# A change to a kernel

A Trainium2 kernel in Tile for eight cores. Each change is traced through the code before it is run; then its result is given, and at the end why.

## The inputs

From the reference program:

~~~python
kernel_name = 'mk_prb_d1_jaxref_r8_1e1753'
~~~

The reference program's inputs, by name, type and shape, before any split over the cores:

~~~text
L0_attn_X: bfloat16 [2, 2048, 128]
L0_attn_Wq: bfloat16 [4, 128, 128]
L0_attn_Wk: bfloat16 [4, 128, 128]
L0_attn_Wv: bfloat16 [4, 128, 128]
L0_attn_Wg: bfloat16 [4, 128, 128]
L0_attn_Wo: bfloat16 [4, 128, 128]
L0_attn_W1: bfloat16 [4, 128, 256]
L0_attn_W2: bfloat16 [4, 256, 128]
L0_attn_ln_scale: bfloat16 [128]
L0_attn_ln_bias: bfloat16 [128]
L0_attn_gn_scale: bfloat16 [4, 128]
L0_attn_gn_bias: bfloat16 [4, 128]
L0_ffn_wg: bfloat16 [128, 8]
L0_ffn_W1: bfloat16 [8, 128, 512]
L0_ffn_b1: bfloat16 [8, 512]
L0_ffn_W2: bfloat16 [8, 512, 128]
L0_ffn_b2: bfloat16 [8, 128]
~~~

## The kernel

This version passes the check below.

~~~python
from contextlib import nullcontext
import numpy as np
import ml_dtypes
from concourse import mybir
import concourse.bass as bass
F32 = mybir.dt.float32
F16 = mybir.dt.float16
I32 = mybir.dt.int32
BF = mybir.dt.bfloat16
ALU = mybir.AluOpType
ACT = mybir.ActivationFunctionType
AX = mybir.AxisListType
L, D, F, H, DH = 4, 128, 256, 8, 16
E, FE = 8, 512
EPS = 1e-5
CAP = int(4096 / 8 * 1.25) + 1
SLOTS = 128
NB, U = 4, 2
NU = NB // U
MAGIC = float(0x5F3759DF)
def input_shard_spec():
    return {"L0_attn_X": ("core_a", ("core_b", "hbm"), None)}
def _tables():
    f32 = np.float32
    gam = (1.0 - np.exp(np.linspace(np.log(1 / 32), np.log(1 / 64), H, dtype=f32))).astype(np.float64)
    t = np.arange(512, dtype=np.float64)
    gq = np.exp((t[:, None] - 256) * np.log(gam)[None, :])
    gk = np.exp(-(t[:, None] - 256) * np.log(gam)[None, :])
    inv = (1.0 / 10000.0 ** (np.arange(0, DH, 2, dtype=f32) / DH)).astype(f32)
    rot = np.zeros((8, 128, 2, 2, NB, 128), f32)
    for c in range(8):
        pos = (np.arange(512) + 512 * (c % 4)).astype(f32)
        ang = (pos[:, None] * inv[None, :]).astype(f32)
        cs, sn = np.cos(ang), np.sin(ang)
        cc = np.repeat(cs, 2, axis=1)
        sg = np.stack([-sn, sn], axis=-1).reshape(512, DH)
        for i, (g, s) in enumerate(((gq, 1.0), (gk, -1.0))):
            tc_ = (g[:, :, None] * cc[:, None, :]).reshape(NB, 128, D)
            ts_ = (g[:, :, None] * s * sg[:, None, :]).reshape(NB, 128, D)
            rot[c, :, i, 0] = tc_.transpose(1, 0, 2)
            rot[c, :, i, 1] = ts_.transpose(1, 0, 2)
    cb = np.zeros((128, 5, 128), f32)
    cb[:, 0] = np.eye(128)
    cb[:, 1] = np.triu(np.ones((128, 128)))
    hh = np.arange(128) // DH
    cb[:, 2] = hh[:, None] == hh[None, :]
    cb[:, 3] = 1.0
    pp, qq = np.arange(128), np.arange(32)
    for i in range(4):
        cb[:, 4, 32 * i:32 * i + 32] = pp[:, None] == 4 * qq[None, :] + i
    cf = np.zeros((8, 128, 80), f32)
    for c in range(8):
        for r in range(8):
            if r // 4 == c // 4 and r < c:
                cf[c, :, r] = (gam ** (512.0 * (c - r)))[hh]
            if r < c:
                cf[c, :, 8 + r] = 1.0
        cf[c, :, 16] = (hh % 2) == 0
        cf[c, :, 17] = (hh % 2) == 1
        cf[c, :, 18:26] = 8 - np.arange(8)
        cf[c, :, 26:34] = np.arange(128)[:, None] + 128 * np.arange(8)[None, :]
        cf[c, :, 34:42] = 128 * np.arange(8)
        cf[c, :, 48:80] = (hh % 2)[:, None] == (np.arange(32) // DH)[None, :]
    dwt = np.zeros((8, 128, 8, 128), f32)
    for c in range(8):
        for r in range(8):
            dwt[c, :, r] = np.diag(cf[c, :, r])
    sel = np.zeros((8, 8, 128), f32)
    for e in range(8):
        sel[e, e] = 1.0
    bf = ml_dtypes.bfloat16
    return rot.astype(bf), cb.astype(bf), cf, sel.astype(bf), dwt.astype(bf)
def kernel(tc, ins, outs):
    nc = tc.nc
    out = outs[0]
    rot_np, cb_np, cf_np, sel_np, dw_np = _tables()
    rot_d = nc.inline_tensor(rot_np, name="rot_tab")
    cb_d = nc.inline_tensor(cb_np, name="cb_tab")
    cf_d = nc.inline_tensor(cf_np, name="cf_tab")
    sel_d = nc.inline_tensor(sel_np, name="sel_tab")
    dw_d = nc.inline_tensor(dw_np, name="dw_tab")
    I = {k[3:]: v for k, v in ins.items()}
    V, A, P, T, S = nc.vector, nc.scalar, nc.gpsimd, nc.tensor, nc.sync
    grp = [list(range(8))]
    with tc.sbuf_pool(name="const", bufs=1) as cp, tc.sbuf_pool(name="work", bufs=2) as wp, \
            tc.psum_pool(name="px", bufs=1) as px, tc.psum_pool(name="pw", bufs=4) as pw:
        def bank(dt=F32):
            return pw.tile([128, 512 if dt == F32 else 1024], dt, tag="w", name="w")
        def mm(o, lhsT, rhs, start, stop=True):
            return T.matmul(o, lhsT=lhsT, rhs=rhs, start=start, stop=stop, skip_group_check=True)
        x = cp.tile([128, NB, D], BF, name="x")
        S.dma_start(out=x[:], in_=I["attn_X"][0].rearrange("(j p) d -> p j d", p=128))
        cb = cp.tile([128, 5, 128], BF, name="cb")
        vecb = cp.tile([128, 2 + 2 * L], BF, name="vecb")
        wqkv = cp.tile([128, L, 384], BF, name="wqkv")
        wg = cp.tile([128, L, D], BF, name="wg")
        wo = cp.tile([128, L, D], BF, name="wo")
        w1 = cp.tile([128, L, F], BF, name="w1")
        w2 = cp.tile([128, L, 2, D], BF, name="w2")
        rot = cp.tile([128, 2, 2, NB, 128], BF, name="rot")
        cf = cp.tile([128, 80], F32, name="cf")
        wgm = cp.tile([128, E], BF, name="wgm")
        sel = cp.tile([8, E, 128], BF, name="sel")
        b1r = cp.tile([E, FE], BF, name="b1r")
        b2r = cp.tile([E, D], BF, name="b2r")
        w1m = cp.tile([128, E, FE], BF, name="w1m")
        w2m = cp.tile([128, E, 4, D], BF, name="w2m")
        pid = S.partition_id()
        def ld(eng, dst, src):
            eng.dma_start(out=dst, in_=src)
        def ld_l(eng, dst, name, ls):
            eng.dma_start(out=dst, in_=I["attn_" + name][ls].rearrange("l d f -> d l f"))
        dw = cp.tile([128, 8, 128], BF, name="dw")
        l0, l1 = slice(0, 1), slice(1, L)
        ld(A, cb[:], cb_d[:, :, :])
        for i in range(2):
            ld(A, vecb[:, i:i + 1], I["attn_ln_" + ("scale", "bias")[i]][:].rearrange("(p o) -> p o", o=1))
        ld_l(A, wqkv[:, l0, 128:256], "Wk", l0)
        ld_l(S, wqkv[:, l0, 256:384], "Wv", l0)
        ld_l(S, wqkv[:, l0, 0:128], "Wq", l0)
        for i in (1, 0):
            ld(S, rot[:, i], rot_d[bass.ds(pid, 1), :, i].rearrange("o p s j f -> p (o s) j f"))
        ld(S, cf[:], cf_d[bass.ds(pid, 1), :, :].rearrange("o p f -> p (o f)"))
        ld_l(S, wg[:, l0], "Wg", l0)
        ld_l(S, wo[:, l0], "Wo", l0)
        for i in range(2):
            ld(S, vecb[:, 2 + i * L:2 + L + i * L], I["attn_gn_" + ("scale", "bias")[i]][:, :].rearrange("l p -> p l"))
        ld(S, dw[:], dw_d[bass.ds(pid, 1)].rearrange("o p r f -> p (o r) f"))
        ld_l(S, w1[:, l0], "W1", l0)
        ld(S, w2[:, l0], I["attn_W2"][l0].rearrange("l (c p) d -> p l c d", c=2))
        ld(S, wgm[:], I["ffn_wg"][:, :])
        for i, n in ((2, "Wv"), (1, "Wk"), (0, "Wq")):
            ld_l(S, wqkv[:, l1, 128 * i:128 * i + 128], n, l1)
        ld_l(S, wg[:, l1], "Wg", l1)
        ld_l(S, wo[:, l1], "Wo", l1)
        def late_loads(after):
            with tc.issue_after(after.ins):
                ld_l(A, w1[:, l1], "W1", l1)
                ld(A, w2[:, l1], I["attn_W2"][l1].rearrange("l (c p) d -> p l c d", c=2))
                ld(A, sel[:], sel_d[:, :, :])
                ld(A, b1r[:], I["ffn_b1"][:, :])
                ld(A, b2r[:], I["ffn_b2"][:, :])
                for g in range(2):
                    es = slice(4 * g, 4 * g + 4)
                    ld(A, w1m[:, es], I["ffn_W1"][es].rearrange("e d f -> d e f"))
                for g in range(2):
                    es = slice(4 * g, 4 * g + 4)
                    ld(A, w2m[:, es], I["ffn_W2"][es].rearrange("e (c p) d -> p e c d", c=4))
        ident, tri, bdm, ones, perm = (cb[:, i] for i in range(5))
        wtab, prior, par, keyc, pcol, e128 = (cf[:, a:b] for a, b in ((0, 8), (8, 16), (16, 18), (18, 26), (26, 34), (34, 42)))
        par32 = cf[:, 48:80]
        nhalf = cp.tile([128, NB], F32, name="nhalf")
        V.memset(nhalf[:], -0.5)
        zz = cp.tile([128, 256], BF, name="zz")
        V.memset(zz[:], 0.0)
        warm = cp.tile([128, 1], F32, name="warm")
        A.activation(warm[:], nhalf[:, 0:1], ACT.Gelu_apprx_tanh)
        st = cp.tile([128, NB, 6], F32, name="st0")
        mv = cp.tile([128, NB, 2], F32, name="mv0")
        for j in range(NB):
            V.bn_stats(st[:, j], x[:, j])
        for j in range(NB):
            V.bn_aggr(mv[:, j], st[:, j])
        ve = cp.tile([128, NB], F32, name="ve0")
        r0 = cp.tile([128, NB], F32, name="r0")
        v01 = cp.tile([128, NB], F32, name="v01")
        r01 = cp.tile([128, NB], F32, name="r01")
        V.tensor_scalar(v01[:], mv[:, :, 1], 1.0 + EPS, EPS * EPS, ALU.mult, ALU.add)
        for u in range(NU):
            js = slice(U * u, U * u + U)
            P.tensor_tensor(r01[:, js], v01[:, js], nhalf[:, js], ALU.pow)
        V.tensor_scalar(ve[:], mv[:, :, 1], EPS, None, ALU.add)
        pow0 = P.tensor_tensor(r0[:], ve[:], nhalf[:], ALU.pow)
        xh0 = cp.tile([128, NB, D], BF, name="xh0")
        for j in range(NB):
            xh_last = V.tensor_scalar(xh0[:, j], x[:, j], mv[:, j, 0:1], r01[:, j:j + 1], ALU.subtract, ALU.mult)
        vec = cp.tile([128, 2 + 2 * L], F32, name="vec")
        lns, lnb = vec[:, 0:1], vec[:, 1:2]
        V.tensor_copy(vec[:, 0:2], vecb[:, 0:2])
        iota_i = cp.tile([128, E * SLOTS], I32, name="iota_i")
        iota = cp.tile([128, E * SLOTS], F16, name="iota")
        wv = wqkv[:, :, 256:384].rearrange("p l (h v) -> p l h v", h=H)
        vm = cp.tile([128, L, H], F32, name="vm")
        wos = cp.tile([128, L, 2, D], BF, name="wos")
        wsum = cp.tile([128, L, 2], F32, name="wsum")
        wrow = cp.tile([128, L, 4], BF, name="wrow")
        w2s = cp.tile([128, L, 2], F32, name="w2s")
        wot = cp.tile([128, L, 2, D], F32, name="wot")
        def prep_v(l):
            V.tensor_reduce(vm[:, l], wv[:, l], axis=AX.X, op=ALU.add)
            V.tensor_scalar(vm[:, l], vm[:, l], 1.0 / DH, None, ALU.mult)
            V.tensor_tensor(wv[:, l], wv[:, l], vm[:, l].unsqueeze(2).to_broadcast([128, H, DH]), ALU.subtract)
        def prep_o(l):
            for k in range(2):
                V.tensor_scalar(wot[:, l, k], wo[:, l], vec[:, 2 + k * L + l:3 + k * L + l], 0.0, ALU.mult, ALU.add, accum_out=wsum[:, l, k:k + 1])
            V.tensor_scalar(wsum[:, l], wsum[:, l], 1.0 / D, None, ALU.mult)
            V.tensor_tensor(wos[:, l], wot[:, l], wsum[:, l].unsqueeze(2).to_broadcast([128, 2, D]), ALU.subtract)
            V.tensor_copy(wrow[:, l, 0:2], wsum[:, l])
            if l < L - 1:
                V.tensor_reduce(w2s[:, l], w2[:, l], axis=AX.X, op=ALU.add)
                V.tensor_scalar(w2s[:, l], w2s[:, l], 1.0 / D, None, ALU.mult)
                V.tensor_tensor(w2[:, l], w2[:, l], w2s[:, l].unsqueeze(2).to_broadcast([128, 2, D]), ALU.subtract)
                V.tensor_copy(wrow[:, l, 2:4], w2s[:, l])
        xres = [px.tile([128, U, D], F32, name=f"xres{u}") for u in range(NU)]
        bb = [px.tile([128, 512], F32, name=f"bb{u}") for u in range(NU)]
        for u in range(NU):
            mm(xres[u][:].rearrange("p j d -> p (j d)"), zz[:, 0:128], zz[:], True)
        xn = cp.tile([128, NB, D], BF, name="xn")
        def residual_init():
            for j in range(NB):
                V.tensor_scalar(xres[j // U][:, j % U], x[:, j], mv[:, j, 0:1], r0[:, j:j + 1], ALU.subtract, ALU.mult)
                A.activation(xn[:, j], xres[j // U][:, j % U], ACT.Copy)
        keep = {}
        def rms(u):
            X = xres[u]
            ss = wp.tile([128, 3], F32, name="ss", bufs=4)
            s6 = wp.tile([128, 6], F32, name="s6", bufs=4)
            sj = wp.tile([128, D], BF, name="sj")
            A.activation(sj[:], X[:, 1], ACT.Square, scale=float(D) ** -0.5, accum_out=ss[:, 2:3])
            V.bn_stats(s6[:], X[:, 0])
            V.bn_aggr(ss[:, 0:2], s6[:])
            v1 = wp.tile([128, U], F32, name="v1", bufs=4)
            V.tensor_scalar(v1[:], ss[:, 1:3], EPS, None, ALU.add)
            rr = wp.tile([128, U], F32, name="rr", bufs=4)
            P.tensor_tensor(rr[:], v1[:], nhalf[:, 0:U], ALU.pow)
            xh = wp.tile([128, U, D], BF, name="xh", bufs=3)
            V.tensor_tensor(xh[:], X[:], rr[:].unsqueeze(2).to_broadcast([128, U, D]), ALU.mult)
            return xh
        def transposed(xh, tp):
            tb = tp.bitcast(BF)
            for i in range(U):
                T.transpose(tb[:, 128 * i:128 * i + 128], xh[:, i], ident)
            xT_ = wp.tile([128, U * 128], BF, name="lnT", bufs=4)
            A.activation(xT_[:], tb[:, 0:U * 128], ACT.Identity, bias=lnb, scale=lns)
            return xT_
        def stage_a1(l, u):
            js = slice(U * u, U * u + U)
            W = U * 128
            xh = xh0[:, js] if l == 0 else rms(u)
            tq = bank()
            lnT = transposed(xh, tq[:, 256:384])
            kv = bb[u][:].rearrange("p (j f) -> p j f", j=U)
            qkv = wp.tile([128, U, 384], BF, name="qkv", bufs=4)
            for i in range(U):
                mm(kv[:, i], lnT[:, 128 * i:128 * i + 128], wqkv[:, l, 128:384], True)
            A.activation(qkv[:, :, 128:256], kv[:, :, 0:128], ACT.Copy)
            A.activation(qkv[:, :, 256:384], kv[:, :, 128:256], ACT.Copy)
            for i in range(U):
                mm(tq[:, 128 * i:128 * i + 128], lnT[:, 128 * i:128 * i + 128], wqkv[:, l, 0:128], True)
            A.activation(qkv[:, :, 0:128], tq[:, 0:W].rearrange("p (j f) -> p j f", j=U), ACT.Copy)
            rq = []
            for i, eng in ((1, V), (0, P)):
                ra = wp.tile([128, U, 128], BF, name=f"ra{i}", bufs=3)
                rb = wp.tile([128, U, 128], BF, name=f"rb{i}", bufs=3)
                src = qkv[:, :, 128 * i:128 * i + 128]
                eng.tensor_tensor(ra[:], src, rot[:, i, 0, js], ALU.mult)
                eng.tensor_tensor(rb[:].rearrange("p j (a s) -> p (j a) s", s=2), src.rearrange("p j (a s) -> p j a s", s=2)[:, :, :, ::-1],
                                  rot[:, i, 1, js].rearrange("p j (a s) -> p (j a) s", s=2), ALU.mult)
                rq.append((ra, rb))
            keep[l, u] = dict(lnT=lnT, qkv=qkv, rk=rq[0], rq=rq[1])
        def state_end(l):
            sp = bank()
            keep[l, "sp"] = sp
            for g in range(4):
                rows = slice(32 * g, 32 * g + 32)
                for i in range(NB):
                    kk = keep[l, i // U]
                    for a in range(2):
                        mm(sp[rows, 384:416], kk["rk"][a][:, i % U, rows], kk["qkv"][:, i % U, 256 + 32 * g:288 + 32 * g], i == 0 and a == 0, i == NB - 1 and a == 1)
            se_ = wp.tile([128, 32], BF, name="se_")
            V.tensor_tensor(se_[:], sp[:, 384:416], par32, ALU.mult)
            keep[l, "se"] = se_
        def state_prefix(l):
            sp = keep[l, "sp"]
            sm = wp.tile([128, NB - 1, 128], BF, name="sm", bufs=2)
            for b in range(NB - 1):
                for i in range(b + 1):
                    kk = keep[l, i // U]
                    for a in range(2):
                        mm(sp[:, 128 * b:128 * b + 128], kk["rk"][a][:, i % U], kk["qkv"][:, i % U, 256:384], i == 0 and a == 0, i == b and a == 1)
            V.tensor_tensor(sm[:], sp[:, 0:384].rearrange("p (b f) -> p b f", b=NB - 1), bdm.unsqueeze(1).to_broadcast([128, NB - 1, 128]), ALU.mult)
            keep[l, "sm"] = sm
        def exchange(l):
            ev = cp.tile([128, 8, 32], BF, name=f"ev{l}")
            se_ = keep[l, "se"]
            with tc.collective(replica_groups=grp, shared_outs=[ev[:]], sems=1) as cc:
                (recv,) = cc.sems
                inc = cc.remote_dma_broadcast_einops(ev[:], se_[:], remote_sem=recv, repeat="R p f -> S p R f")
                cc.wait_inc(recv, inc, acquire=[ev[:]])
            keep[l, "ev"] = ev
        def stage_a2(l, u):
            k = keep[l, u]
            W = U * 128
            qtp = bank()
            for c, r in ((W, k["rk"]), (0, k["rq"])):
                for i in range(U):
                    for a in range(2):
                        mm(qtp[:, c + 128 * i:c + 128 * i + 128], r[a][:, i], ident, a == 0, a == 1)
            qT = wp.tile([128, W], BF, name="qT", bufs=3)
            kT = wp.tile([128, 2, W], BF, name="kT", bufs=3)
            A.activation(kT[:, 0], qtp[:, W:2 * W], ACT.Copy, scale=par[:, 0:1])
            V.tensor_scalar(kT[:, 1], qtp[:, W:2 * W], par[:, 1:2], None, ALU.mult)
            A.activation(qT[:], qtp[:, 0:W], ACT.Copy)
            k["qT"] = qT
            ams = []
            for g in range(4):
                at = bank()
                rows = slice(32 * g, 32 * g + 32)
                for i in range(U):
                    for e in range(2):
                        c = 256 * i + 128 * e
                        mm(at[:, c:c + 128], kT[rows, e, 128 * i:128 * i + 128], qT[rows, 128 * i:128 * i + 128], True)
                am = wp.tile([128, 2 * U, 128], BF, name=f"am{g}", bufs=2)
                if g % 2 == 0:
                    V.tensor_tensor(am[:], at[:].rearrange("p (a n) -> p a n", n=128), tri.unsqueeze(1).to_broadcast([128, 2 * U, 128]), ALU.mult)
                else:
                    ar = wp.tile([128, 2 * U, 128], BF, name=f"ar{g}", bufs=2)
                    keep["a0"] = A.activation(ar[:], at[:].rearrange("p (a n) -> p a n", n=128), ACT.Copy)
                    P.affine_select(am[:], ar[:], pattern=[[0, 2 * U], [1, 128]], compare_op=ALU.is_ge, fill=0.0, base=0, channel_multiplier=-1)
                ams.append(am)
            gp = bank()
            mm(gp[:, 0:W], wg[:, l], k["lnT"][:], True)
            th = wp.tile([128, W], BF, name="th")
            A.activation(th[:], gp[:, 0:W], ACT.Tanh, scale=0.5)
            gT = wp.tile([128, W], BF, name="gT", bufs=4)
            V.scalar_tensor_tensor(gT[:], th[:], 1.0, gp[:, 0:W], ALU.add, ALU.mult)
            k["gT"] = gT
            y = bb[u]
            sm = keep[l, "sm"]
            first = True
            for i in range(U):
                j = U * u + i
                if j > 0:
                    mm(y[:, 128 * i:128 * i + 128], qT[:, 128 * i:128 * i + 128], sm[:, j - 1], first, False)
                    first = False
                for h in range(H):
                    mm(y[:, 128 * i + 16 * h:128 * i + 16 * h + 16], ams[h // 2][:, 2 * i + h % 2], k["qkv"][:, i, 256 + 16 * h:272 + 16 * h], first, False)
                    first = False
        def cross_state(l):
            ev = keep[l, "ev"]
            s0p = bank()
            for r in range(8):
                mm(s0p[:, 0:32], dw[:, r], ev[:, r], r == 0, r == 7)
            s0 = wp.tile([128, 128], BF, name="s0")
            V.tensor_tensor(s0[:].rearrange("p (g f) -> p g f", g=4), s0p[:, 0:32].unsqueeze(1).to_broadcast([128, 4, 32]), bdm.rearrange("p (g f) -> p g f", g=4), ALU.mult)
            keep[l, "s0"] = s0
        def stage_b(l, u, after):
            k = keep[l, u]
            y, qT, gT, s0 = bb[u], k["qT"], k["gT"], keep[l, "s0"]
            W = U * 128
            X = xres[u]
            for i in range(U):
                sl = slice(128 * i, 128 * i + 128)
                mm(y[:, sl], qT[:, sl], s0[:], False)
            sq = wp.tile([128, W], F32, name="sq")
            A.activation(sq[:], y[:, 0:W], ACT.Square)
            G = U * H
            gv = wp.tile([128, G], F32, name="gv")
            gr = V.tensor_reduce(gv[:], sq[:].rearrange("p (a v) -> p a v", v=DH), axis=AX.X, op=ALU.add)
            keep.setdefault("gv0", gr)
            V.tensor_scalar(gv[:], gv[:], 1.0 / DH, EPS, ALU.mult, ALU.add)
            gy = wp.tile([128, G], F32, name="gy")
            gt = wp.tile([128, G], F32, name="gt")
            V.tensor_scalar(gy[:].bitcast(I32), gv[:].bitcast(I32), -0.5, MAGIC, ALU.mult, ALU.add)
            for _ in range(2):
                V.tensor_tensor(gt[:], gy[:], gy[:], ALU.mult)
                V.scalar_tensor_tensor(gt[:], gt[:], -0.5, gv[:], ALU.mult, ALU.mult)
                V.scalar_tensor_tensor(gy[:], gt[:], 1.5, gy[:], ALU.add, ALU.mult)
            yn = wp.tile([128, W], BF, name="yn")
            V.tensor_tensor(yn[:].rearrange("p (a v) -> p a v", v=DH), y[:, 0:W].rearrange("p (a v) -> p a v", v=DH), gy[:].unsqueeze(2).to_broadcast([128, G, DH]), ALU.mult)
            ytp = y[:, 256:384].bitcast(BF)
            for i in range(U):
                T.transpose(ytp[:, 128 * i:128 * i + 128], yn[:, 128 * i:128 * i + 128], ident)
            yg = wp.tile([128, W], BF, name="yg")
            V.tensor_tensor(yg[:], ytp[:, 0:W], gT[:], ALU.mult)
            for i in range(U):
                sl = slice(128 * i, 128 * i + 128)
                mm(X[:, i], gT[:, sl], wos[:, l, 1], False, False)
                mm(X[:, i], yg[:, sl], wos[:, l, 0], False)
            if l == L - 1:
                for i in range(U):
                    sl = slice(128 * i, 128 * i + 128)
                    mm(y[:, i:i + 1], gT[:, sl], wrow[:, l, 1:2], i == 0, False)
                    mm(y[:, i:i + 1], yg[:, sl], wrow[:, l, 0:1], False)
                V.tensor_tensor(mean[u][:], mean[u][:], y[:, 0:U], ALU.add)
                js = slice(U * u, U * u + U)
                V.tensor_tensor(base[:, js], base[:, js], mean[u][:].unsqueeze(2).to_broadcast([128, U, D]), ALU.add)
            lnT = transposed(rms(u), y[:, 384:512])
            for c in range(2):
                mm(y[:, W * c:W * c + W], w1[:, l, 128 * c:128 * c + 128], lnT[:], True)
            hT = wp.tile([128, 2, W], BF, name="hT", bufs=3)
            with tc.issue_after(after.ins) if after else nullcontext():
                h_inst = A.activation(hT[:].rearrange("p c w -> p (c w)"), y[:, 0:2 * W], ACT.Gelu_apprx_tanh)
            for i in range(U):
                for c in range(2):
                    mm(X[:, i], hT[:, c, 128 * i:128 * i + 128], w2[:, l, c], False, c == 1)
            for i in range(U if l < L - 1 else 0):
                sl = slice(128 * i, 128 * i + 128)
                mm(y[:, i:i + 1], gT[:, sl], wrow[:, l, 1:2], i == 0, False)
                mm(y[:, i:i + 1], yg[:, sl], wrow[:, l, 0:1], False, False)
                for c in range(2):
                    mm(y[:, i:i + 1], hT[:, c, sl], wrow[:, l, 2 + c:3 + c], False, c == 1)
            mts = mean[u]
            if l == 0:
                V.tensor_copy(mts[:], y[:, 0:U])
            elif l < L - 1:
                V.tensor_tensor(mts[:], mts[:], y[:, 0:U], ALU.add)
            return h_inst
        base = cp.tile([128, NB, D], F32, name="base")
        mean = [cp.tile([128, U], F32, name=f"mean{u}") for u in range(NU)]
        def layer(l, after=None):
            for u in range(NU):
                stage_a1(l, u)
            state_end(l)
            exchange(l)
            state_prefix(l)
            for u in range(NU):
                stage_a2(l, u)
            if l == 0:
                late_loads(keep["a0"])
            cross_state(l)
            if l == 0:
                with tc.issue_after(xh_last.ins):
                    V.tensor_scalar(vec[:, 2:], vecb[:, 2:], 0.5, None, ALU.mult)
                    residual_init()
                    prep_o(0)
            hi_ = [stage_b(l, u, after) for u in range(NU)]
            if l == 0:
                with tc.issue_after(keep["gv0"].ins), tc.high_priority(offset=-2000):
                    for k in range(1, L):
                        prep_v(k)
                        prep_o(k)
            return hi_[-1]
        prep_v(0)
        layer(0)
        h1 = layer(1)
        with tc.high_priority(offset=-4000):
            xT_p = bank(BF)
            for j in range(NB):
                T.transpose(xT_p[:, 128 * j:128 * j + 128], x[:, j], ident)
            xT = cp.tile([128, 512], BF, name="xT")
            A.activation(xT[:], xT_p[:, 0:512], ACT.Copy)
            lg = bank()
            for j in range(NB):
                mm(lg[:, 8 * j:8 * j + 8], xT[:, 128 * j:128 * j + 128], wgm[:], j == 0)
            mm(lg[:, 32:40], ones, wgm[:], False)
            cs = cp.tile([128, E], F32, name="cs")
            V.tensor_copy(cs[:], lg[:, 32:40])
            lgs = cp.tile([128, NB, E], F32, name="lgs")
            V.tensor_tensor(lgs[:], cs[:].unsqueeze(1).to_broadcast([128, NB, E]), mv[:, :, 0:1].to_broadcast([128, NB, E]), ALU.mult)
            V.tensor_tensor(lgs[:], lg[:, 0:32].rearrange("p (j e) -> p j e", j=NB), lgs[:], ALU.subtract)
            V.tensor_tensor(lgs[:], lgs[:], r0[:].unsqueeze(2).to_broadcast([128, NB, E]), ALU.mult)
            mx = cp.tile([128, NB], F32, name="mx")
            V.tensor_reduce(mx[:], lgs[:], axis=AX.X, op=ALU.max)
            V.tensor_tensor(lgs[:], lgs[:], mx[:].unsqueeze(2).to_broadcast([128, NB, E]), ALU.subtract)
            tz = cp.tile([128, NB, E], F32, name="tz")
            A.activation(tz[:], lgs[:], ACT.Tanh, scale=0.5)
            den = cp.tile([128, NB, E], F32, name="den")
            V.tensor_scalar(den[:], tz[:], -1.0, 1.0, ALU.mult, ALU.add)
            V.reciprocal(den[:], den[:])
            V.scalar_tensor_tensor(tz[:], tz[:], 1.0, den[:], ALU.add, ALU.mult)
            sm_ = cp.tile([128, NB], F32, name="sm_")
            V.tensor_reduce(sm_[:], tz[:], axis=AX.X, op=ALU.add)
            cw = cp.tile([128, NB], F32, name="cw")
            V.reciprocal(cw[:], sm_[:])
            key = cp.tile([128, NB, E], F32, name="key")
            V.tensor_scalar(key[:], lgs[:], 0.0, None, ALU.is_ge)
            V.tensor_tensor(key[:], key[:], keyc.unsqueeze(1).to_broadcast([128, NB, E]), ALU.mult)
            V.tensor_reduce(mx[:], key[:], axis=AX.X, op=ALU.max)
            oh = cp.tile([128, NB, E], BF, name="oh")
            V.tensor_tensor(oh[:], key[:], mx[:].unsqueeze(2).to_broadcast([128, NB, E]), ALU.is_equal)
            cum = bank()
            for j in range(NB):
                mm(cum[:, 8 * j:8 * j + 8], tri, oh[:, j], j == 0, j == 0)
                for i in range(j):
                    mm(cum[:, 8 * j:8 * j + 8], ones, oh[:, i], False, i == j - 1)
            for i in range(NB):
                mm(cum[:, 32:40], ones, oh[:, i], False, i == 3)
            cnt = cp.tile([128, E], F32, name="cnt")
            V.tensor_copy(cnt[:], cum[:, 32:40])
            cums = cp.tile([128, NB, E], F32, name="cums")
            V.tensor_tensor(cums[:], cum[:, 0:32].rearrange("p (j e) -> p j e", j=NB), oh[:], ALU.mult)
            cnts = cp.tile([128, 8, E], F32, name="cnts")
            with tc.collective(replica_groups=grp, shared_outs=[cnts[:]], sems=1) as cc:
                (recv,) = cc.sems
                inc = cc.remote_dma_broadcast_einops(cnts[:], cnt[:], remote_sem=recv, repeat="R p f -> S p R f")
                cc.wait_inc(recv, inc, acquire=[cnts[:]])
            rk = cp.tile([128, NB], F32, name="rk")
            V.tensor_reduce(rk[:], cums[:], axis=AX.X, op=ALU.add)
            ok = cp.tile([128, NB], F32, name="ok")
            V.tensor_scalar(ok[:], rk[:], float(SLOTS), None, ALU.is_le)
            V.tensor_scalar(rk[:], rk[:], 1.0, None, ALU.subtract)
            se = cp.tile([128, NB, E], F32, name="se")
            V.tensor_tensor(se[:], oh[:], e128.unsqueeze(1).to_broadcast([128, NB, E]), ALU.mult)
            sb = cp.tile([128, NB], F32, name="sb")
            V.tensor_reduce(sb[:], se[:], axis=AX.X, op=ALU.add)
            slot = cp.tile([128, NB], F32, name="slot")
            V.tensor_tensor(slot[:], rk[:], sb[:], ALU.add)
            V.scalar_tensor_tensor(slot[:], slot[:], 1.0, ok[:], ALU.add, ALU.mult)
            V.tensor_scalar(slot[:], slot[:], -1.0, None, ALU.add)
            lo = cp.tile([128, NB], BF, name="lo")
            hi = cp.tile([128, NB], BF, name="hi")
            V.tensor_tensor(hi[:], sb[:], ok[:], ALU.mult)
            V.tensor_tensor(lo[:], slot[:], hi[:], ALU.subtract)
            ovm = cp.tile([128, 1], F32, name="ovm")
            V.tensor_reduce(ovm[:], cnt[:], axis=AX.X, op=ALU.max)
            ovi = cp.tile([128, 1], I32, name="ovi")
            V.tensor_copy(ovi[:], ovm[:])
            off = cp.tile([128, E], F32, name="off")
            V.tensor_tensor(cnts[:], cnts[:], prior.unsqueeze(2).to_broadcast([128, 8, E]), ALU.mult)
            V.tensor_reduce(off[:], cnts[:].rearrange("p r e -> p e r"), axis=AX.X, op=ALU.add)
            V.tensor_tensor(se[:], oh[:], off[:].unsqueeze(1).to_broadcast([128, NB, E]), ALU.mult)
            gate = cp.tile([128, NB], F32, name="gate")
            V.tensor_reduce(gate[:], se[:], axis=AX.X, op=ALU.add)
            V.tensor_tensor(gate[:], gate[:], rk[:], ALU.add)
            V.scalar_tensor_tensor(gate[:], gate[:], float(CAP), cw[:], ALU.is_lt, ALU.mult)
            P.iota(iota_i[:], pattern=[[1, E * SLOTS]], base=0, channel_multiplier=0)
            P.tensor_copy(iota[:], iota_i[:])
            pm = cp.tile([128, NB, E * SLOTS], BF, name="pm")
            for j in range(NB):
                V.tensor_scalar(pm[:, j], iota[:], slot[:, j:j + 1], None, ALU.is_equal)
            xg = cp.tile([128, E * SLOTS], BF, name="xg")
            for g in range(2):
                xp = bank()
                for j in range(NB):
                    mm(xp[:], xn[:, j], pm[:, j, 512 * g:512 * g + 512], j == 0, j == 3)
                A.activation(xg[:, 512 * g:512 * g + 512], xp[:], ACT.Copy)
            srp = bank()
            for j in range(NB):
                sl = slice(128 * j, 128 * j + 128)
                mm(srp[:, sl], hi[:, j:j + 1].to_broadcast([128, 128]), ident, j == 0, False)
                mm(srp[:, sl], lo[:, j:j + 1].to_broadcast([128, 128]), ident, False)
            srow = cp.tile([128, 512], F16, name="srow")
            A.activation(srow[:], srp[:], ACT.Copy)
            pt = cp.tile([128, E, 512], BF, name="pt")
            for e in range(E):
                V.tensor_scalar(pt[:, e], srow[:], pcol[:, e:e + 1], None, ALU.is_equal)
            ys = cp.tile([128, E, D], BF, name="ys")
            hss = []
            with tc.issue_after(h1.ins):
                for e in range(E):
                    hp = bank()
                    for c in range(4):
                        sl = slice(128 * c, 128 * c + 128)
                        mm(hp[:, sl], b1r[:, sl], sel[:, e], c == 0, False)
                        mm(hp[:, sl], w1m[:, e, sl], xg[:, 128 * e:128 * e + 128], False)
                    hs = wp.tile([128, 4, 128], BF, name="hsg", bufs=8)
                    gm = A.activation(hs[:].rearrange("p c s -> p (c s)"), hp[:], ACT.Gelu)
                    hss.append(hs)
            for q in range(4):
                yp = bank()
                for e in (2 * q, 2 * q + 1):
                    yq = yp[:, 128 * (e % 2):128 * (e % 2) + 128]
                    mm(yq, sel[:, e], b2r[:], e % 2 == 0, False)
                    for c in range(4):
                        mm(yq, hss[e][:, c], w2m[:, e, c], False, c == 3)
                A.activation(ys[:, 2 * q:2 * q + 2].rearrange("p e d -> p (e d)"), yp[:, 0:256], ACT.Copy)
                mo = bank()
            for j in range(NB):
                for e in range(E):
                    mm(mo[:, 128 * j:128 * j + 128], pt[:, e, 128 * j:128 * j + 128], ys[:, e], j == 0 and e == 0, e == 7)
            for j in range(NB):
                V.scalar_tensor_tensor(base[:, j], mo[:, 128 * j:128 * j + 128], gate[:, j:j + 1], x[:, j], ALU.mult, ALU.add)
        layer(2, gm)
        ovr = nc.values_load(ovi[0:1, 0:1], min_val=0, max_val=512)
        with tc.If(ovr > SLOTS):
            xnT_p = bank(BF)
            ohT_p = bank(BF)
            ohv = wp.tile([128, NB, E], BF, name="ohv", bufs=1)
            nok = wp.tile([128, NB], F32, name="nok", bufs=1)
            V.tensor_scalar(nok[:], ok[:], -1.0, 1.0, ALU.mult, ALU.add)
            V.tensor_tensor(ohv[:], oh[:], nok[:].unsqueeze(2).to_broadcast([128, NB, E]), ALU.mult)
            for j in range(NB):
                T.transpose(xnT_p[:, 128 * j:128 * j + 128], xn[:, j], ident)
                T.transpose(ohT_p[0:8, 128 * j:128 * j + 128], ohv[:, j], ident)
            xnT = wp.tile([128, 512], BF, name="xnT", bufs=1)
            V.tensor_copy(xnT[:], xnT_p[:, 0:512])
            ohT = wp.tile([8, 512], BF, name="ohT", bufs=1)
            V.tensor_copy(ohT[:], ohT_p[0:8, 0:512])
            mo = bank()
            for e in range(E):
                mk = bank()
                mm(mk[:], sel[:, e], ohT[:], True)
                xm = wp.tile([128, 512], BF, name="xm", bufs=1)
                V.tensor_tensor(xm[:], xnT[:], mk[:], ALU.mult)
                b1e = wp.tile([8, FE], BF, name="b1e", bufs=1)
                V.tensor_scalar(b1e[:], b1r[:], sel[:, e, 0:1], None, ALU.mult)
                for c in range(4):
                    hp = bank()
                    mm(hp[:], b1e[:, 128 * c:128 * c + 128], ohT[:], True, False)
                    mm(hp[:], w1m[:, e, 128 * c:128 * c + 128], xm[:], False)
                    hs = wp.tile([128, 512], BF, name="hs", bufs=2)
                    A.activation(hs[:], hp[:], ACT.Gelu)
                    mm(mo[:], w2m[:, e, c], hs[:], e == 0 and c == 0, False)
            mm(mo[:], b2r[:], ohT[:], False)
            mos = wp.tile([128, 512], BF, name="mos", bufs=1)
            V.tensor_copy(mos[:], mo[:])
            for j in range(NB):
                T.transpose(xnT_p[:, 128 * j:128 * j + 128], mos[:, 128 * j:128 * j + 128], ident)
            for j in range(NB):
                V.scalar_tensor_tensor(base[:, j], xnT_p[:, 128 * j:128 * j + 128], gate[:, j:j + 1], base[:, j], ALU.mult, ALU.add)
        layer(L - 1)
        allf = cp.tile([128, 8, 512], BF, name="allf")
        fo = cp.tile([128, 512], BF, name="fo")
        ov = out[:, :, :].flatten().rearrange("(r p f) -> p r f", r=8, p=128)
        for u in range(NU):
            fin = cp.tile([128, U, D], BF, name=f"fin{u}")
            V.tensor_tensor(fin[:], xres[u][:], base[:, U * u:U * u + U], ALU.add)
            pb = bank()
            for i in range(U):
                rows = slice(32 * (U * u + i), 32 * (U * u + i) + 32)
                for q in range(4):
                    mm(pb[rows, 128 * q:128 * q + 128], perm[:, 32 * q:32 * q + 32], fin[:, i], True)
            ps = slice(64 * u, 64 * u + 64)
            A.activation(fo[ps, 0:256], pb[ps, 0:256], ACT.Copy)
            V.tensor_copy(fo[ps, 256:512], pb[ps, 256:512])
        with tc.collective(replica_groups=grp, shared_outs=[allf[:]], sems=1) as cc:
            (recv,) = cc.sems
            inc = cc.remote_dma_broadcast_einops(allf[:], fo[:], remote_sem=recv, repeat="R p f -> S p R f")
            cc.wait_inc(recv, inc, acquire=[allf[:]])
        S.dma_start(out=ov[:, 0:4], in_=allf[:, 0:4])
        A.dma_start(out=ov[:, 4:8], in_=allf[:, 4:8])
~~~

## The check

Each version is built for the chip and then run in the instruction-level simulator with its race detector on. The run must end, and the outputs must be finite and agree with the reference within bounds. A version can fail by a data race, a semaphore race, a deadlock, NaN or inf, wrong values, a read of memory that it has not written, or a refusal by the build. The simulator fills memory that was never written with NaN and refuses most reads of bytes that still belong to an earlier tile. Tile gives a tile its slot at its first write; tiles of one tag take their slots in the order in which the code first writes them, while other ready work may be reordered; a deadlock over slots is found when the kernel is built.

## Change 1, to the kernel above

~~~diff
--- before.py
+++ after.py
@@ -83,9 +83,12 @@
     V, A, P, T, S = nc.vector, nc.scalar, nc.gpsimd, nc.tensor, nc.sync
     grp = [list(range(8))]
     with tc.sbuf_pool(name="const", bufs=1) as cp, tc.sbuf_pool(name="work", bufs=2) as wp, \
-            tc.psum_pool(name="px", bufs=1) as px, tc.psum_pool(name="pw", bufs=4) as pw:
+            tc.psum_pool(name="px", bufs=1) as px, tc.psum_pool(name="pw", bufs=4) as pw, \
+            tc.psum_pool(name="pm", bufs=1) as pmo:
         def bank(dt=F32):
             return pw.tile([128, 512 if dt == F32 else 1024], dt, tag="w", name="w")
+        def mbank(dt=F32):
+            return pmo.tile([128, 512 if dt == F32 else 1024], dt, tag="m", name="m")
         def mm(o, lhsT, rhs, start, stop=True):
             return T.matmul(o, lhsT=lhsT, rhs=rhs, start=start, stop=stop, skip_group_check=True)
         x = cp.tile([128, NB, D], BF, name="x")
@@ -129,14 +132,15 @@
         ld_l(S, w1[:, l0], "W1", l0)
         ld(S, w2[:, l0], I["attn_W2"][l0].rearrange("l (c p) d -> p l c d", c=2))
         ld(S, wgm[:], I["ffn_wg"][:, :])
-        for i, n in ((2, "Wv"), (1, "Wk"), (0, "Wq")):
-            ld_l(S, wqkv[:, l1, 128 * i:128 * i + 128], n, l1)
+        ld_l(S, wqkv[:, l1, 256:384], "Wv", l1)
+        ld_l(S, wo[:, l1], "Wo", l1)
+        ld(S, w2[:, l1], I["attn_W2"][l1].rearrange("l (c p) d -> p l c d", c=2))
+        ld_l(S, wqkv[:, l1, 128:256], "Wk", l1)
+        ld_l(S, wqkv[:, l1, 0:128], "Wq", l1)
         ld_l(S, wg[:, l1], "Wg", l1)
-        ld_l(S, wo[:, l1], "Wo", l1)
+        ld_l(S, w1[:, l1], "W1", l1)
         def late_loads(after):
             with tc.issue_after(after.ins):
-                ld_l(A, w1[:, l1], "W1", l1)
-                ld(A, w2[:, l1], I["attn_W2"][l1].rearrange("l (c p) d -> p l c d", c=2))
                 ld(A, sel[:], sel_d[:, :, :])
                 ld(A, b1r[:], I["ffn_b1"][:, :])
                 ld(A, b2r[:], I["ffn_b2"][:, :])
@@ -151,7 +155,7 @@
         par32 = cf[:, 48:80]
         nhalf = cp.tile([128, NB], F32, name="nhalf")
         V.memset(nhalf[:], -0.5)
-        zz = cp.tile([128, 256], BF, name="zz")
+        zz = cp.tile([128, 512], BF, name="zz")
         V.memset(zz[:], 0.0)
         warm = cp.tile([128, 1], F32, name="warm")
         A.activation(warm[:], nhalf[:, 0:1], ACT.Gelu_apprx_tanh)
@@ -192,19 +196,21 @@
             V.tensor_tensor(wv[:, l], wv[:, l], vm[:, l].unsqueeze(2).to_broadcast([128, H, DH]), ALU.subtract)
         def prep_o(l):
             for k in range(2):
-                V.tensor_scalar(wot[:, l, k], wo[:, l], vec[:, 2 + k * L + l:3 + k * L + l], 0.0, ALU.mult, ALU.add, accum_out=wsum[:, l, k:k + 1])
+                A.activation(wot[:, l, k], wo[:, l], ACT.Copy, scale=vec[:, 2 + k * L + l:3 + k * L + l], accum_out=wsum[:, l, k:k + 1])
             V.tensor_scalar(wsum[:, l], wsum[:, l], 1.0 / D, None, ALU.mult)
             V.tensor_tensor(wos[:, l], wot[:, l], wsum[:, l].unsqueeze(2).to_broadcast([128, 2, D]), ALU.subtract)
             V.tensor_copy(wrow[:, l, 0:2], wsum[:, l])
             if l < L - 1:
-                V.tensor_reduce(w2s[:, l], w2[:, l], axis=AX.X, op=ALU.add)
+                for k in range(2):
+                    wj = wp.tile([128, D], BF, name="wj")
+                    A.activation(wj[:], w2[:, l, k], ACT.Copy, accum_out=w2s[:, l, k:k + 1])
                 V.tensor_scalar(w2s[:, l], w2s[:, l], 1.0 / D, None, ALU.mult)
                 V.tensor_tensor(w2[:, l], w2[:, l], w2s[:, l].unsqueeze(2).to_broadcast([128, 2, D]), ALU.subtract)
                 V.tensor_copy(wrow[:, l, 2:4], w2s[:, l])
-        xres = [px.tile([128, U, D], F32, name=f"xres{u}") for u in range(NU)]
+        xall = px.tile([128, NB, D], F32, name="xall")
+        xres = [xall[:, U * u:U * u + U] for u in range(NU)]
         bb = [px.tile([128, 512], F32, name=f"bb{u}") for u in range(NU)]
-        for u in range(NU):
-            mm(xres[u][:].rearrange("p j d -> p (j d)"), zz[:, 0:128], zz[:], True)
+        mm(xall[:].rearrange("p j d -> p (j d)"), zz[:, 0:128], zz[:], True)
         xn = cp.tile([128, NB, D], BF, name="xn")
         def residual_init():
             for j in range(NB):
@@ -224,7 +230,7 @@
             rr = wp.tile([128, U], F32, name="rr", bufs=4)
             P.tensor_tensor(rr[:], v1[:], nhalf[:, 0:U], ALU.pow)
             xh = wp.tile([128, U, D], BF, name="xh", bufs=3)
-            V.tensor_tensor(xh[:], X[:], rr[:].unsqueeze(2).to_broadcast([128, U, D]), ALU.mult)
+            V.tensor_tensor(xh[:], X, rr[:].unsqueeze(2).to_broadcast([128, U, D]), ALU.mult)
             return xh
         def transposed(xh, tp):
             tb = tp.bitcast(BF)
@@ -418,6 +424,10 @@
                 stage_a2(l, u)
             if l == 0:
                 late_loads(keep["a0"])
+            if l < L - 1:
+                with tc.high_priority(offset=-300):
+                    prep_v(l + 1)
+                    prep_o(l + 1)
             cross_state(l)
             if l == 0:
                 with tc.issue_after(xh_last.ins):
@@ -425,22 +435,17 @@
                     residual_init()
                     prep_o(0)
             hi_ = [stage_b(l, u, after) for u in range(NU)]
-            if l == 0:
-                with tc.issue_after(keep["gv0"].ins), tc.high_priority(offset=-2000):
-                    for k in range(1, L):
-                        prep_v(k)
-                        prep_o(k)
             return hi_[-1]
         prep_v(0)
         layer(0)
         h1 = layer(1)
         with tc.high_priority(offset=-4000):
-            xT_p = bank(BF)
+            xT_p = mbank(BF)
             for j in range(NB):
                 T.transpose(xT_p[:, 128 * j:128 * j + 128], x[:, j], ident)
             xT = cp.tile([128, 512], BF, name="xT")
             A.activation(xT[:], xT_p[:, 0:512], ACT.Copy)
-            lg = bank()
+            lg = mbank()
             for j in range(NB):
                 mm(lg[:, 8 * j:8 * j + 8], xT[:, 128 * j:128 * j + 128], wgm[:], j == 0)
             mm(lg[:, 32:40], ones, wgm[:], False)
@@ -469,7 +474,7 @@
             V.tensor_reduce(mx[:], key[:], axis=AX.X, op=ALU.max)
             oh = cp.tile([128, NB, E], BF, name="oh")
             V.tensor_tensor(oh[:], key[:], mx[:].unsqueeze(2).to_broadcast([128, NB, E]), ALU.is_equal)
-            cum = bank()
+            cum = mbank()
             for j in range(NB):
                 mm(cum[:, 8 * j:8 * j + 8], tri, oh[:, j], j == 0, j == 0)
                 for i in range(j):
@@ -521,11 +526,11 @@
                 V.tensor_scalar(pm[:, j], iota[:], slot[:, j:j + 1], None, ALU.is_equal)
             xg = cp.tile([128, E * SLOTS], BF, name="xg")
             for g in range(2):
-                xp = bank()
+                xp = mbank()
                 for j in range(NB):
                     mm(xp[:], xn[:, j], pm[:, j, 512 * g:512 * g + 512], j == 0, j == 3)
                 A.activation(xg[:, 512 * g:512 * g + 512], xp[:], ACT.Copy)
-            srp = bank()
+            srp = mbank()
             for j in range(NB):
                 sl = slice(128 * j, 128 * j + 128)
                 mm(srp[:, sl], hi[:, j:j + 1].to_broadcast([128, 128]), ident, j == 0, False)
@@ -539,7 +544,7 @@
             hss = []
             with tc.issue_after(h1.ins):
                 for e in range(E):
-                    hp = bank()
+                    hp = mbank()
                     for c in range(4):
                         sl = slice(128 * c, 128 * c + 128)
                         mm(hp[:, sl], b1r[:, sl], sel[:, e], c == 0, False)
@@ -548,14 +553,14 @@
                     gm = A.activation(hs[:].rearrange("p c s -> p (c s)"), hp[:], ACT.Gelu)
                     hss.append(hs)
             for q in range(4):
-                yp = bank()
+                yp = mbank()
                 for e in (2 * q, 2 * q + 1):
                     yq = yp[:, 128 * (e % 2):128 * (e % 2) + 128]
                     mm(yq, sel[:, e], b2r[:], e % 2 == 0, False)
                     for c in range(4):
                         mm(yq, hss[e][:, c], w2m[:, e, c], False, c == 3)
                 A.activation(ys[:, 2 * q:2 * q + 2].rearrange("p e d -> p (e d)"), yp[:, 0:256], ACT.Copy)
-                mo = bank()
+                mo = mbank()
             for j in range(NB):
                 for e in range(E):
                     mm(mo[:, 128 * j:128 * j + 128], pt[:, e, 128 * j:128 * j + 128], ys[:, e], j == 0 and e == 0, e == 7)
@@ -605,7 +610,7 @@
         ov = out[:, :, :].flatten().rearrange("(r p f) -> p r f", r=8, p=128)
         for u in range(NU):
             fin = cp.tile([128, U, D], BF, name=f"fin{u}")
-            V.tensor_tensor(fin[:], xres[u][:], base[:, U * u:U * u + U], ALU.add)
+            V.tensor_tensor(fin[:], xres[u], base[:, U * u:U * u + U], ALU.add)
             pb = bank()
             for i in range(U):
                 rows = slice(32 * (U * u + i), 32 * (U * u + i) + 32)
~~~

### Trace

1. The diff, hunk by hunk.
   - Pools: adds PSUM pool `pm` (`bufs=1`) and `mbank()`, tag "m".
   - Loads: the layer 1 to 3 slices of `w1` and `w2` move from `late_loads` on A to S; `Wv`, `Wo`, `Wk`, `Wq`, `Wg` are reordered.
   - `zz` grows from 256 to 512 columns.
   - `prep_o`: the `vec`-scaled copies of `wo` and the row sums of `w2` move from V to A with `accum_out`; new work tag "wj".
   - `xres0` and `xres1` become halves of one tile `xall`, zeroed by one matmul.
   - `rms` and the final add drop `[:]` from `X` and `xres[u]`.
   - `layer`: `prep_v(l + 1)`, `prep_o(l + 1)` are inserted before `cross_state(l)`; the loop over layers 1 to 3 after `stage_b` is removed.
   - MoE section: all `bank()` calls become `mbank()`.

2. PSUM space. Before: xres0, xres1, bb0, bb1 and four "w" slots, 8 banks. After: `xall` is 4*128*4 = 2048 bytes, one bank; bb0 and bb1 add two; "w" has four; "m" has one. The sum is 8 of 8 banks, so it fits.

3. Do the halves of `xall` lose partial sums to each other through the bits? The only `start=True` into that bank is the zeroing matmul `mm(xall[:].rearrange("p j d -> p (j d)"), zz[:, 0:128], zz[:], True)`, 128 by 512 outputs, within one bank. It sets the bits of all 512 columns. Every `mm(X[:, i], ...)` passes False, so it adds. The Trainium skill's PSUM page says V and A writes do not alter the bits, so the seed from `residual_init` is accumulated onto, as intended.

4. Can V or A read one half while T writes the other, in the same bank? They are slices of one tile, and Tile serializes two engines' accesses to one bank within a tensor. This costs time only. All traced accesses are ordered in code order, so no cycle arises from it.

5. Are the slices legal where a tile stood? `X[:, 1]`, `X[:, i]` and `xres[j // U][:, j % U]` index a view of shape [128, 2, 128]. The two whole-tile uses, in `rms` and in `fin`, were changed to match.

6. One slot for tag "m". Order of first writes: xT_p, lg, cum, xp (g=0), xp (g=1), srp, hp for e=0..7, yp for q=0..3, mo. xT_p ends at the copy to `xT`, before `lg` is written. lg ends at the two V reads into `cs` and `lgs`, before `oh` exists. cum ends at `cnt` and `cums`. Each xp ends at its copy to `xg`, srp at `srow`, each hp at its Gelu. The eight `hs` tiles have eight slots, so Gelu 7 waits on no yp.

7. `mo = mbank()` stands inside the q loop. Does it take the only slot while yp for q=1 needs it? A slot is given at first write, and the first three `mo` tiles are never written. The fourth is first written after the loop, when yp of q=3 has been read into `ys`. No deadlock is found here. The overflow branch still uses `bank()`, with xnT_p and `mo` held and two slots left for mk and hp.

8. Moved loads. `late_loads` no longer writes `w1[:, l1]` and `w2[:, l1]`; the S lines write the same bytes earlier in the code, ahead of `prep_o(1)`, which reads `w2[:, 1]`. Writers come before readers.

9. New A operands. `A.activation(wot[:, l, k], wo[:, l], ACT.Copy, scale=vec[...], accum_out=...)` uses a [128, 1] fp32 scale, a form ScalarE takes as a per-partition operand; `kT[:, 0]` already uses Copy with such a scale. `wj` is a [128, 128] scratch with two slots and no reader. Legal in type and memory.

10. Who writes the scale before its first read? `prep_o(l)` reads `vec[:, 2 + k * L + l:3 + k * L + l]`. The first call in code order is now `prep_o(1)`, made by `layer(0)`: with L=4 and l=1, k=0 reads column 3 and k=1 reads column 7.

11. Writers of `vec`. Before `layer(0)` there is only `V.tensor_copy(vec[:, 0:2], vecb[:, 0:2])`, columns 0 and 1. The writer of columns 2 to 9 is `V.tensor_scalar(vec[:, 2:], vecb[:, 2:], 0.5, None, ALU.mult)`, in the `if l == 0:` block after `cross_state(l)`. The inserted `if l < L - 1:` block is before `cross_state(l)`. In layer 0 the code order is therefore: read columns 3 and 7, then write columns 2 to 9.

12. Could scheduling repair this? Tile takes dependencies from the traced access order. The later write becomes a write after the read and must wait for it. `tc.high_priority(offset=-300)` shifts priority, not that edge, and `issue_after(xh_last.ins)` only delays the write. The removed loop ran after that block, under `issue_after(keep["gv0"].ins)`, so it found the columns filled. The read therefore meets unwritten bytes on every schedule and every core.

13. Consequence. `vec` lies in the `bufs=1` const pool, and its slot was taken by the copy into columns 0 and 1, so the read is in its own tile but never written, holding NaN. `wot[:, 1]`, `wsum[:, 1]`, `wos[:, 1]` and `wrow[:, 1]` would become NaN, and layer 1 would carry it into `xall`. `prep_o(0)`, after the write, is sound; `prep_o(2)` and `prep_o(3)` also follow it.

14. Weighing. Banks, bits, the single MoE slot and the moved loads close. The certain fault is the read of `vec[:, 3:4]` by the first A activation of `prep_o(1)`, ahead of its writer. It is met before any NaN reaches an output, so the expected failure is a read of memory never written, with NaN as the alternative label of the same fault.

Verdict before the run: it reads memory that it has not written, or goes out of bounds (chance of passing: 3 in 100).

### Result

The version read memory that it had not written, or went out of bounds.

~~~text
concourse.bass_interp.WorkerFailure: Worker process crashed during simulation: 1 (exit code 1), 2 (exit code 1), 3 (exit code 1), 4 (exit code 1), 5 (exit code 1), 6 (exit code 1), 7 (exit code 1), 8 (exit code 1)
Worker 1 raised RuntimeError: Attempt to read data for sbuf tensor vec_183 (id: 33) accessed memory that's uninitialized
(The other workers' errors are in this exception's `raised`, and on stderr.)
~~~

## Trying a fix

Steps 10 to 13 found it: `vec_183` is the tile `vec`, which `prep_o(1)` reads at columns 3 and 7 before their only write. Worker 1 names it; all eight workers crashed. Moving that write ahead keeps the new place of the preparation.

~~~diff
--- before.py
+++ after.py
@@ -425,4 +425,6 @@
             if l == 0:
                 late_loads(keep["a0"])
+                with tc.issue_after(xh_last.ins):
+                    V.tensor_scalar(vec[:, 2:], vecb[:, 2:], 0.5, None, ALU.mult)
             if l < L - 1:
                 with tc.high_priority(offset=-300):
@@ -432,5 +434,4 @@
             if l == 0:
                 with tc.issue_after(xh_last.ins):
-                    V.tensor_scalar(vec[:, 2:], vecb[:, 2:], 0.5, None, ALU.mult)
                     residual_init()
                     prep_o(0)
~~~

Columns 2 to 9 of `vec` are now written once, before `prep_o(1)` in code order, so every `prep_o` call waits for them. `vecb` is loaded earlier, and `xh_last` precedes the write, so no cycle arises. No tile or byte is added, and PSUM stays at 8 banks. The remaining risk is a fault that the crash hid, in the shared `xall` bank, the `accum_out` sums or the single "m" slot; none is seen in the code. Chance of passing: 88 in 100.

The patched version passed the check.

The pass confirms that `vec` columns 2 to 9 are filled before `prep_o(1)` reads them; the patched version was not run on a chip. The patch cures the fault: the same write is traced earlier, still under `issue_after(xh_last.ins)`. The data does not need that edge to `xh_last`, but the write already had it before the patch, and the patch adds no other. It gives up no part of the change. By the code, the write could also stand next to `V.tensor_copy(vec[:, 0:2], vecb[:, 0:2])` (not run).

## Why change 1 failed

The deciding rule comes from Tile's dependency tracking: edges follow the traced order of accesses, so a write traced after a read waits for that read, and priority cannot reverse the edge. Before the change, the loop over `prep_o(k)` was traced after the `if l == 0:` block that fills these columns.

A chip would be harmed: `wos[:, 1]` and `wrow[:, 1, 0:2]` would be built from whatever SBUF bytes stood in `vec`, giving wrong values in layer 1 (not run).

The trace in hindsight. The forecast was right, and steps 10 to 12 decided it. The column numbers recount correctly: 2 + 0*4 + 1 = 3 and 2 + 1*4 + 1 = 7. The bank sum recounts to 1 + 2 + 4 + 1 = 8. Step 13 says too much in one detail: `wrow[:, 1, 0:2]` comes from `wsum` and so from `vec`, while `wrow[:, 1, 2:4]` comes from `w2s` and would hold no NaN from it. The patched version keeps `xall`, the single "m" slot, the moved loads and the A-engine sums, so its pass settles for the simulator the doubts that steps 2 to 9 weighed, except for the values of the overflow branch in step 7: nothing printed shows that `tc.If(ovr > SLOTS)` was taken. Step 13's path of NaN into layer 1 was not run, since the read was refused first.

To carry over. When a block that prepares a later layer is moved earlier, list for each tile slice it reads the line that writes that slice, and check that this line is still traced first on the first trip; a write to other columns of the same tile does not count.
